# A change to a kernel

A Trainium2 kernel in raw Bass. Each change is traced through the code before it is run; then its result is given, and at the end why.

## The inputs

The reference program's inputs, by name, type and shape:

~~~text
x: float32 [8, 256, 128]
ctx_1024: float32 [8, 64, 128]
L0_attn_W_Q: float32 [16, 64, 128]
L0_attn_W_K: float32 [16, 64, 128]
L0_attn_W_V: float32 [16, 64, 128]
L0_attn_W_O: float32 [16, 128, 64]
L0_xattn_Wq: float32 [128, 128]
L0_xattn_bq: float32 [128]
L0_xattn_Wk: float32 [128, 128]
L0_xattn_bk: float32 [128]
L0_xattn_Wv: float32 [128, 128]
L0_xattn_bv: float32 [128]
L0_xattn_Wo: float32 [128, 128]
L0_xattn_bo: float32 [128]
L0_ffn_router_w: float32 [128, 14]
L0_ffn_rms_w: float32 [14, 128]
L0_ffn_w1: float32 [14, 128, 256]
L0_ffn_w2: float32 [14, 256, 128]
L0_ffn_rms_w_s: float32 [2, 128]
L0_ffn_w1_s: float32 [2, 128, 256]
L0_ffn_w2_s: float32 [2, 256, 128]
L1_attn_W_q: float32 [512, 128]
L1_attn_W_k: float32 [512, 128]
L1_attn_W_v: float32 [128, 128]
L1_attn_W_alpha_w: float32 [512, 128]
L1_attn_W_alpha_b: float32 [512]
L1_attn_W_o: float32 [128, 128]
L1_xattn_Wq: float32 [128, 128]
L1_ffn_router_w: float32 [64, 128]
L1_ffn_e_bias: float32 [64]
L1_ffn_Wg: float32 [64, 128, 64]
L1_ffn_Wu: float32 [64, 128, 64]
L1_ffn_Wd: float32 [64, 64, 128]
L1_ffn_SWg: float32 [128, 128]
L1_ffn_SWu: float32 [128, 128]
L1_ffn_SWd: float32 [128, 128]
~~~

## The kernel

This version passes the check below. Parts that the changes do not touch are left out, as marked.

~~~python
import math
from contextlib import ExitStack
import numpy as np
import concourse.bass as bass
from concourse import mybir
from concourse.alu_op_type import AluOpType as ALU
ACT = mybir.ActivationFunctionType
AX = mybir.AxisListType
F32 = mybir.dt.float32
F32R = mybir.dt.float32r
I32 = mybir.dt.int32
U32 = mybir.dt.uint32
ds = bass.ds
B, S, D = 8, 256, 128
# ... lines 15 to 18 left out
NC_ = N // CH
# ... lines 20 to 32 left out
def decoder_program(nc, a, out):
# ... lines 34 to 90 left out
    with ctx:
        PS = ctx.enter_context(nc.psum_tensor("PS", [128, 8 * CH], F32))
        def bank(n, w=CH, k=1):
            return PS[:, n * CH:n * CH + (k - 1) * CH + w]
# ... lines 95 to 98 left out
        ident = sb("ident", [128, 128])
# ... lines 100 to 374 left out
        def ln_transpose(pe, n, c, src=None, ready=None):
            for t in tiles(c):
                pe.wait_ge(sem(ready or "ln_x"), t + 1 if ready else T * n + t + 1)
                last = pe.transpose(ln_bank(n, c)[:, t % 4 * 128:t % 4 * 128 + 128], (src or X)[:, t, :], ident[:, :])
            last.then_inc(sem("ln_T"), 1)
# ... lines 380 to 406 left out
        def in_turn(first, second, behind):
            for c in range(NC_ + behind):
                if c < NC_:
                    first(c)
                if c >= behind:
                    second(c - behind)
        @block.sync
        def _(sp):
# ... lines 415 to 479 left out
            sp.wait_ge(sem("x_added"), NC_ + NC_)
# ... lines 481 to 520 left out
        def _(pool):
            pool.memset(ident[:, :], 0.0).then_inc(sem("zeroed"), 1)
# ... lines 523 to 529 left out
            pool.affine_select(out=ident[:, :], in_=ident[:, :], compare_op=ALU.not_equal, fill=1.0,
# ... lines 531 to 659 left out
            pool.wait_ge(sem("x_added"), NC_ + NC_)
# ... lines 661 to 717 left out
        def _(act):
# ... lines 719 to 760 left out
            in_turn(lambda c: ln_norm(act, 0, c), lambda c: ln_hi(act, 0, c), 1)
# ... lines 762 to 779 left out
            in_turn(norm_and_scale, scaled_T, 1)
# ... lines 781 to 915 left out
                act.wait_ge(sem("e_pe"), c + 1)
                act.activation(PE_T[:, c * CH:c * CH + CH], bank(c)[0:64, :], ACT.Copy).then_inc(sem("e_act"), 1)
            in_turn(lambda c: ln_norm(act, 4, c), lambda c: ln_hi(act, 4, c), 1)
# ... lines 919 to 979 left out
        def _(dve):
            dve.wait_ge(sem("consts"), 7)
            dve.memset(sel2[:, 64:72].bitcast(F32), 0.0)
            dve.tensor_tensor(sel2[:, 0:64], ident[:, 0:64], ident[:, 64:128], ALU.add).then_inc(sem("sel2_done"), 1)
            dve.tensor_reduce(halfones[:, :], ident[:, :].rearrange("p (a c) -> p a c", a=2), AX.X, ALU.add).then_inc(sem("halves"), 1)
# ... lines 985 to 1106 left out
                dve.tensor_tensor(x, x, bank(b), ALU.add).then_inc(sem("x_added"), 1)
# ... lines 1108 to 1111 left out
                dve.wait_ge(sem("x_added"), c + 1)
# ... lines 1113 to 1263 left out
            dve.tensor_tensor(sel32[:, :], ident[0:64, 0:32], ident[0:64, 32:64], ALU.add).then_inc(sem("sel32_done"), 1)
# ... lines 1265 to 1445 left out
                dve.wait_ge(sem("e_pe"), NC_ + c + 1)
                add_bank(c, 4 + c)
                dve.wait_ge(sem("x_added"), NC_ + c + 1)
# ... lines 1449 to 1541 left out
        def _(pe):
# ... lines 1543 to 1592 left out
            def transposes(g, k):
# ... lines 1594 to 1596 left out
                for h in range(2):
                    for j, c in enumerate((h * 128, 256 + h * 256, 384 + h * 256)):
                        last = pe.transpose(bank(4 + h)[:, j * 128:j * 128 + 128], P[:, slot, c:c + 128], ident[:, :])
# ... lines 1600 to 1645 left out
            in_turn(lambda c: ln_transpose(pe, 0, c), project_query, 2)
# ... lines 1647 to 1657 left out
                pe.wait_ge(sem("x_added"), c + 1)
# ... lines 1659 to 1662 left out
            in_turn(lambda c: ln_transpose(pe, 1, c, XS, "xs_done"), gate_logits, 1)
            def residual():
                for t in range(T):
                    pe.matmul(bank(t // 4)[:, t % 4 * 128:t % 4 * 128 + 128], X[:, t, :], ident[:, :],
# ... lines 1667 to 1704 left out
            def gather_T(j):
# ... lines 1706 to 1710 left out
                pe.transpose(slot_xT, XG[j % RING][:, :], ident[:, :]).then_inc(sem("xt_ready"), 1)
# ... lines 1712 to 1718 left out
            def hidden_T(j):
# ... lines 1720 to 1722 left out
                pe.transpose(slot_hT[:, 0:128], hS[j % 2][:, 0:128], ident[:, :])
                pe.transpose(slot_hT[:, 128:256], hS[j % 2][:, 128:256], ident[:, :]).then_inc(sem("ht_ready"), 1)
# ... lines 1725 to 1740 left out
            for i in range(NT + 3):
# ... lines 1742 to 1751 left out
                if 2 <= i < 2 + NC_:
                    pe.wait_ge(sem("sums_out"), i - 1)
                    for t in tiles(i - 2):
                        last = pe.transpose(bank(i - 2)[:, t % 4 * 128:t % 4 * 128 + 128], OT[:, t * 128:t * 128 + 128], ident[:, :])
# ... lines 1756 to 1769 left out
            def pair_sum(b):
# ... lines 1771 to 1774 left out
                for n, y in enumerate((X, GA, GB)):
                    last = pe.matmul(sum2(b), ident[:, :], y[:, 2 * b:2 * b + 2, :].rearrange("p t d -> p (t d)"), start=n == 0, stop=n == 2)
                last.then_inc(sem("y_sum"), 1)
            def pair_T(b):
# ... lines 1779 to 1781 left out
                for t in pair(b):
                    last = pe.transpose(part(XT2, t), X[:, t, :], ident[:, :])
# ... lines 1784 to 1797 left out
            def decays_T(q, dst):
                pe.wait_ge(sem("log_sum"), 2 * q + 2)
                for r in range(2):
                    for n, c in ((0, S), (1, 0)):
                        last = pe.transpose(dst[0:32, c + r * 128:c + r * 128 + 128], ABs[:, q, r, n, :, :].rearrange("p b h -> p (b h)"), ident[:, :])
# ... lines 1803 to 1823 left out
            token_products(T - 2)
            def inputs_out(g, h):
                if g in (0, 4):
                    pe.wait_ge(sem("wu_done"), g // 4 + 1)
                if g:
                    pe.wait_ge(sem("diff_done"), 2 * g - 1 + h)
                for n in range(4):
                    last = pe.matmul(state_input(h)[:, n * S:n * S + S], dsel[g % 4][:, 4 * h + n, :], WUr[g // 4][:, 1, :], start=True, stop=True)
                last.then_inc(sem("u_bc"), 1)
            def weights_out(g, h, first=False):
                if first:
                    if h:
                        pe.wait_ge(sem("w0_out"), 1)
                elif 2 * g + h >= 1:
                    pe.wait_ge(sem("scan2_done"), 2 * g + h)
                else:
                    pe.wait_ge(sem("w0_out"), 2)
                for n in range(4):
                    last = pe.matmul(FW[:, n * S:n * S + S], dsel[g % 4][:, 4 * h + n, :], WUr[g // 4][:, 0, :], start=True, stop=True)
                last.then_inc(sem("w_bc"), 1)
            def states_product(g):
                pe.wait_ge(sem("scan1_done"), 2 * g + 2)
                if g >= 2:
                    pe.wait_ge(sem("y_out"), g - 1)
                for r in range(2):
                    y = y_bank(g)[:, r * 128:r * 128 + 128]
                    pe.matmul(y, ident[:, :], X[:, 2 * g + r, :], start=r == 0, stop=False, skip_group_check=True)
                    for h in range(H1):
                        last = pe.matmul(y, r0b[g % 2][:, h * S + r * 128:h * S + r * 128 + 128], wo1[:, :],
                                         start=False, stop=False, skip_group_check=True)
                last.then_inc(sem("y0_done"), 1)
            def floors_product(g):
                pe.wait_ge(sem("scan2_done"), 2 * g + 2)
                for r in range(2):
                    y = y_bank(g)[:, r * 128:r * 128 + 128]
                    for h in range(H1):
                        last = pe.matmul(y, rb[g % 2][:, h * S + r * 128:h * S + r * 128 + 128], wo1e[:, :],
                                         start=False, stop=h == H1 - 1, skip_group_check=True)
                last.then_inc(sem("y1_done"), 1)
            pe.wait_ge(sem("dsel_done"), 4)
            pe.wait_ge(sem("wu_done"), 1)
            pe.wait_ge(sem("ln_x"), T * 3)
            pe.wait_ge(sem("ab_in"), 1)
            weights_out(0, 0, first=True)
            token_products(T - 1)
            weights_out(0, 1, first=True)
            pe.wait_ge(sem("vp_done"), 2 * B)
            pe.wait_ge(sem("qs_done"), T)
            inputs_out(0, 0)
            pe.wait_ge(sem("z_pos"), T)
            inputs_out(0, 1)
            for g in range(B):
                if g == 1:
                    pe.wait_ge(sem("pr_done"), T)
                    decays_T(1, bank(3))
                if g == 2:
                    pe.wait_ge(sem("ab_in"), 2)
                if g:
                    weights_out(g - 1, 0)
                    states_product(g - 1)
                if g + 1 < B:
                    inputs_out(g + 1, 0)
                if g:
                    weights_out(g - 1, 1)
                if g + 1 < B:
                    inputs_out(g + 1, 1)
                if g >= 2:
                    floors_product(g - 2)
            weights_out(B - 1, 0)
            states_product(B - 1)
            weights_out(B - 1, 1)
            floors_product(B - 2)
            floors_product(B - 1)
            pe.wait_ge(sem("diff_done"), 2 * B)
            pe.wait_ge(sem("scan2_done"), 2 * B)
            pe.wait_ge(sem("y_out"), B)
            def context_scores(c):
                pe.wait_ge(sem("ln_hi"), turn(3, c) + 1)
                for t in tiles(c):
                    b = t // 2
# ... lines 1904 to 1910 stand in the diff
                if t % 4 == 3:
                    last.then_inc(sem("e_pe"), 1)
            for t in range(T):
                pe.wait_ge(sem("e_act"), 2 + t // 4 + 1)
                last = pe.matmul(bank(4 + t // 4)[:, t % 4 * 128:t % 4 * 128 + 128], PE_T[:, t * 128:t * 128 + 128], vE[:, t // 2, :],
                                 start=True, stop=True)
                if t % 4 == 3:
                    last.then_inc(sem("e_pe"), 1)
            def router_logits(c):
                cc = slice(c * CH, c * CH + CH)
                pe.wait_ge(sem("ln_lo"), NC_ + B + c + 1)
                mm3(bank(4 + c), (wr1h[:, :], wr1l[:, :]), (XTh[:, cc], XTl[:, cc])).then_inc(sem("router_T"), 1)
            def logits_by_token(h):
                pe.wait_ge(sem("router_out"), 2 * h + 2)
                for t in range(8 * h, 8 * h + 8):
                    last = pe.transpose(bank(4 + h)[:, t % 8 * E1:t % 8 * E1 + E1], FL[:, t * 128:t * 128 + 128], ident[0:64, 0:64])
                last.then_inc(sem("logits_T"), 1)
            def router_step(c):
# ... lines 1929 to 1934 stand in the diff
                pe.wait_ge(sem("sh_hl"), on("sh_hl", c + 1))
                mm3(bank(c), (wshh[:, 256:384], wshl[:, 256:384]), (FHH[:, c % 2, :], FHL[:, c % 2, :]),
                    start=False, skip=True).then_inc(sem("sh_down"), 1)
            def gate_product(k):
                s, c = k // 4 % 4, k % 4
                return (W3h[s][:, 0:128], W3l[s][:, 0:128]), (XTh[:, c * CH:c * CH + CH], XTl[:, c * CH:c * CH + CH])
            def up_product(k):
                s, c = k // 4 % 4, k % 4
                return (W3h[s][:, 128:256], W3l[s][:, 128:256]), (XTh[:, c * CH:c * CH + CH], XTl[:, c * CH:c * CH + CH])
            def early_unit(k):
                if k % 4 == 0:
                    pe.wait_ge(sem(f"w3_in{k // 4}"), 16)
                pe.wait_ge(sem("f_exp"), 2)
                pe.wait_ge(sem("fg_done"), k + 2)
                mm3(bank(4), *gate_product(k)).then_inc(sem("g_ready"), 1)
                pe.wait_ge(sem("ft_done"), k + 2)
                mm3(bank(5 if k < 14 else 6), *up_product(k)).then_inc(sem("fu_ready"), 1)
            for c in range(NC_):
                cc = slice(c * CH, c * CH + CH)
                if c:
                    pe.wait_ge(sem("sh_sg"), on("sh_sg", c))
                mm3(bank(6), (wshh[:, 0:128], wshl[:, 0:128]), (XTh[:, cc], XTl[:, cc])).then_inc(sem("sh_g"), 1)
                if c:
                    pe.wait_ge(sem("sh_h"), on("sh_h", c))
                mm3(bank(7), (wshh[:, 128:256], wshl[:, 128:256]), (XTh[:, cc], XTl[:, cc])).then_inc(sem("sh_u"), 1)
                for k in EARLY[c]:
                    early_unit(k)
                if c:
                    shared_down(c - 1)
            shared_down(NC_ - 1)
            pe.wait_ge(sem("sh_h"), on("sh_h", NC_))
            pe.wait_ge(sem("ft_done"), 14 + 2)
            for t in range(T):
                pe.wait_ge(sem("gates_split"), 1 + t // 8)
                last = pe.transpose(bank(GATE_BANKS[t // 4])[:, t % 4 * 128:t % 4 * 128 + 128], GI1[:, t, :].bitcast(F32), ident[:, :])
                if t % 4 == 3:
                    last.then_inc(sem("gates_T"), 1)
            def coef_back(c):
                if c >= 2:
                    pe.wait_ge(sem("coef_T"), c - 1)
                for t in tiles(c):
                    last = pe.transpose(bank(4 + c % 2 * 2)[0:64, t % 4 * 128:t % 4 * 128 + 128], FM[:, t, :], ident[:, :])
                last.then_inc(sem("gates_T"), 1)
            def f_down(U, k):
                s, c = (k - 3) // 4 % 4, (k - 3) % 4
                pe.wait_ge(sem("fhl_done"), U)
                mm3(bank(c), (W3h[s][:, 256:384], W3l[s][:, 256:384]), (FHH[:, (k - 3) % 4, :], FHL[:, (k - 3) % 4, :]),
                    start=False, skip=True).then_inc(sem("fdown_done"), 1)
            def gate_weights(k):
                s, c = k // 4, k % 4
                if k < 4:
                    pe.wait_ge(sem("gates_out"), k + 1)
                if k >= 2:
                    pe.wait_ge(sem("fh_done"), k)
                pe.matmul(bank(GATE_BANKS[k % 2]), fsel[s][:, :, :].rearrange("p e i -> p (e i)"), SELT1[:, c * CH:c * CH + CH],
                          start=True, stop=True).then_inc(sem("fgb_ready"), 1)
            pe.wait_ge(sem("f_sel"), 4)
            for k in range(16):
                gate_weights(k)
                if k == 1:
                    pe.wait_ge(sem("gates_out"), NC_)
                    pe.wait_ge(sem("f_step"), F_STEPS)
                    coef_back(0)
                    coef_back(1)
                if k >= 3:
                    f_down(k, k)
                if k in (2, 3):
                    coef_back(k)
                if k + 1 in EARLY_LATE:
                    pe.wait_ge(sem("coef_T"), NC_)
                    early_unit(EARLY_LATE[k + 1])
            def expert_unit(i, k):
                U, s = i * 16 + k, k // 4
                if k % 4 == 0:
                    pe.wait_ge(sem(f"w3_in{s}"), i * 16 + 16)
                pe.wait_ge(sem("fg_done"), U + 1)
                mm3(bank(4 + k % 2), *gate_product(k)).then_inc(sem("g_ready"), 1)
                pe.wait_ge(sem("fh_done"), U)
                mm3(bank(6 + k % 2), *up_product(k)).then_inc(sem("fu_ready"), 1)
                f_down(U, k)
# ... lines 2015 to 2021 left out
            for t in range(T):
                pe.wait_ge(sem("sums_out"), NC_ + t // 4 + 1)
                last = pe.transpose(bank(4 + t // 4)[:, t % 4 * 128:t % 4 * 128 + 128], OT1[:, t * 128:t * 128 + 128], ident[:, :])
# ... lines 2025 to 2032 left out
    both = lambda n: np.concatenate([v["L0_ffn_" + n + "_s"], v["L0_ffn_" + n]])
# ... lines 2034 to 2061 left out
~~~

## The check

Each version is built for the chip and then run in the instruction-level simulator with its race detector on. The run must end, and the outputs must be finite and agree with the reference within bounds. A version can fail by a data race, a semaphore race, a deadlock, NaN or inf, wrong values, a read of memory that it has not written, or a refusal by the build. The simulator fills memory that was never written with NaN and refuses most reads of bytes that still belong to an earlier tile. The race detector takes semaphore waits and drains, with what follows from them, as order. Queue order serves between TensorE's matmuls and transposes, except in the row-tile case below; on another engine it does not order a compute instruction's write after an earlier compute instruction's read, whatever the distance. It also counts as data races, when nothing orders them, two engines on one PSUM bank and 32-partition quadrant, reads included; two matmuls from different row tiles of one tiling mode into one bank and quadrant; and two Pool instructions in which different Q7 cores both read or both write the same 16 partitions, the cores being counted from each operand's start partition. A wait on an engine's compute instruction covers its earlier compute instructions. Most reads of SBUF or PSUM bytes last written under another tensor's name are refused, padding included.

## Change 1, to the kernel above

~~~diff
--- before.py
+++ after.py
@@ -1904,7 +1904,18 @@
                     last = pe.matmul(bank(4 + t // 8)[:, t % 8 * SC:t % 8 * SC + SC], XTf[:, t * 128:t * 128 + 128],
                                      KK[:, b * SC:b * SC + SC], start=True, stop=True)
                 last.then_inc(sem("es_ready"), 1)
-            in_turn(lambda c: ln_transpose(pe, 3, c), context_scores, 1)
+            def keep_clock(n):
+                for _ in range(n):
+                    pe.matmul(bank(7)[:, 0:128], ident[:, :], ident[:, :], start=True, stop=True)
+            for c in range(2):
+                ln_transpose(pe, 3, c)
+            keep_clock(10)
+            context_scores(0)
+            for c in range(2, NC_):
+                ln_transpose(pe, 3, c)
+                context_scores(c - 1)
+            context_scores(NC_ - 1)
+            keep_clock(20)
             for t in range(T):
                 pe.wait_ge(sem("e_prob"), t // 8 + 1)
                 last = pe.transpose(bank(t // 4)[0:64, t % 4 * 128:t % 4 * 128 + 128], SE[:, t, :], ident[:, :])
@@ -1929,6 +1940,7 @@
                 router_logits(c)
                 if c % 2:
                     logits_by_token(c // 2)
+            keep_clock(5)
             in_turn(lambda c: ln_transpose(pe, 4, c), router_step, 2)
             residual()
             def shared_down(c):
~~~

### Trace

1. The diff, hunk by hunk.
 - Hunk one adds `keep_clock(n)`: n fp32 matmuls of `ident` by `ident` into `bank(7)[:, 0:128]`, with no wait and no increment.
 - It also replaces `in_turn(lambda c: ln_transpose(pe, 3, c), context_scores, 1)` by written-out loops, with `keep_clock(10)` after two transposes and `keep_clock(20)` after the last scores.
 - Hunk two adds `keep_clock(5)` after `def router_step`, before `in_turn(lambda c: ln_transpose(pe, 4, c), router_step, 2)`.
 - Only PSUM bank 7 and `ident` gain accesses. No semaphore, shape or allocation changes.

2. Does the unrolled loop keep the old order?
 - `in_turn` with behind=1 runs `c in range(NC_ + 1)`. The code takes token tiles four to a bank and T is 16 (`turn` and e_pe use t // 4), so NC_ is 4.
 - Old order: T0; T1, S0; T2, S1; T3, S2; S3.
 - New order: T0, T1, fillers, S0; c=2 gives T2, S1; c=3 gives T3, S2; then S3.
 - The sequence is equal, and every wait inside `ln_transpose` and `context_scores` goes with its call. No wait was lost and no cycle is added, since the fillers wait on nothing.

3. Is the filler a legal instruction?
 - The output is 128 fp32 columns, 512 bytes, inside one 2 KiB bank. Both operands are SBUF fp32 [128, 128], and all 128 partitions are used.
 - `residual` already gives `ident[:, :]` as one operand, and `pair_sum` gives it as the other.
 - The bytes of `ident` come from the Pool memset and `affine_select`, long before; PE has used it for every `ln_transpose` since n=0, so its readiness was met earlier on this queue. No later writer of `ident` is printed.
 - With start=True the result is the identity, finite. The operands are legal and written.

4. Does `keep_clock(10)` meet an older user of bank 7?
 - Just above stand `pe.wait_ge(sem("diff_done"), 2 * B)`, `pe.wait_ge(sem("scan2_done"), 2 * B)` and `pe.wait_ge(sem("y_out"), B)`, B=8.
 - The printed readers' counters for `state_input`, `FW` and `y_bank` are thereby at their last values, 16, 16 and 8, before any filler.
 - What remains is `ln_bank(3, c)`, whose definition is left out. Were it to include bank 7 for c of 0 or 1, ten fillers would spoil a transpose; the printed lines do not show it. This place is left open rather than judged.

5. Does a filler break an open accumulation group through the has_written bits?
 - The Trainium skill's PSUM page says a first matmul of a group clears the bits of the whole 2 KiB bank in the quadrants it writes.
 - The floors groups end with `stop=h == H1 - 1`, all issued before. `context_scores` writes `bank(4 + t // 8)`, which is bank 4 for t 0..7 and bank 5 for t 8..15, with start=True, stop=True.
 - Bank 7 has no open group among the printed lines at the first two calls.

6. Does `keep_clock(20)` meet a reader?
 - It follows `context_scores(3)`, which begins with `pe.wait_ge(sem("ln_hi"), turn(3, c) + 1)` for c=3. That semaphore is raised by ACT, after `ln_norm` on the same engine. Whether some other reader of `ln_bank` trails it is not printed.
 - The scores are in banks 4 and 5, read elsewhere for e_prob; bank 7 is not among them.
 - Next come transposes of SE into `bank(t // 4)[0:64, ...]`, banks 0 to 3, then the products into `bank(4 + t // 4)`. For t=12..15 that is bank 7, written after the fillers. Both are full-row TensorE instructions, where queue order serves, and start=True overwrites.
 - So the twenty fillers leave no value behind in bank 7.

7. What lies directly before `keep_clock(5)` on the PE queue?
 - The loop `for t in range(T)`: wait e_act at `2 + t // 4 + 1`, matmul into `bank(4 + t // 4)[:, t % 4 * 128:...]`, and at t % 4 == 3 `last.then_inc(sem("e_pe"), 1)`.
 - First trip, t=0: bank 4 columns 0..127. Middle, t=7: bank 5 columns 384..511, e_pe goes to 6. t=12: bank 7 columns 0..127. Last, t=15: bank 7 columns 384..511, e_pe goes from 7 to 8.
 - After that only the `def`s of `router_logits`, `logits_by_token` and `router_step` follow, which issue nothing. The five fillers therefore come right behind the t=15 matmul, with no wait between.

8. Who reads bank 7 after e_pe reaches 8?
 - DVE: `dve.wait_ge(sem("e_pe"), NC_ + c + 1)` then `add_bank(c, 4 + c)`. For c=3 the wait is for 8 and the bank is 4 + 3 = 7.
 - The add is `dve.tensor_tensor(x, x, bank(b), ALU.add).then_inc(sem("x_added"), 1)`, reading the bank into X; the head of `add_bank` is left out, yet this increment matches `dve.wait_ge(sem("x_added"), NC_ + c + 1)` behind the call.
 - The same increment that lets DVE start also precedes the fillers on PE. DVE reads bank 7 columns 0..511 while PE writes columns 0..127 of it in all four quadrants.

9. Could any wait make PE hold until that read is over?
 - `keep_clock` holds no `wait_ge`. The last wait on PE is `sem("e_act")` at 2 + 3 + 1 = 6, raised by ACT copying PE_T, before the t=12 matmul itself, so it says nothing of the DVE add.
 - In the passing order the next PE instruction was `ln_transpose(pe, 4, 0)`, which waits on `ln_x` at T*4 + 1, and bank 7 is next written in `router_logits(3)` after `ln_lo`. Those waits come behind the fillers now.
 - No line closes the question. It is a write after read, and a PE write against a DVE read in one bank and quadrant, unordered. The skill's PSUM page says such overlap is not arbitrated and raises a collision.

10. What else would it do?
 - Tile t=12's context output would likely be replaced by the identity before the add, since five matmuls follow at once: X[:, 12, :] would gain ones on its diagonal. The values would be finite but wrong.
 - That consequence stands behind the unordered pair, which the detector meets whatever the timing.

11. Weighing. The loop rewrite and the operands hold; `keep_clock(10)` and `keep_clock(20)` rest partly on the unprinted `ln_bank`. The certain fault is `keep_clock(5)` against `add_bank(3, 7)`: nothing orders the two on any schedule. Wrong values in token tile 12 rank second, as a result of the same pair. The forecast is a data race on PSUM bank 7.

Verdict before the run: it fails with a data race (chance of passing: 3 in 100).

### Result

The version failed with a data race.

~~~text
PsumBankConflict: PSUM bank conflict (core 0): DVE READ(PS) and the earlier PE WRITE(PS) both use PSUM bank 7, partitions 0-31, and nothing orders them: the earlier instruction is PE instruction #3028 and engine DVE is only synchronized with PE instructions through #3023.
Prior Instruction I-8546 :  PE Matmult out=[dt.float32@PS_set+3584:[[4096, 128], [1, 128]]] in=[dt.float32@ident_set:[[128, 128], [1, 128]], dt.float32@ident_set:[[128, 128], [1, 128]]] start_tensor_calc=True stop_tensor_calc=True tile_size=(128, 128) tile_position=(0, 0) 
Current Instruction I-4601 : DVE TensorTensor wait:S[e_pe]>=8 out=[dt.float32@Xp_set+1792:[[2304, 128], [1, 512]]] in=[dt.float32@Xp_set+1792:[[2304, 128], [1, 512]], dt.float32@PS_set+3584:[[4096, 128], [1, 512]]] op=AluOpType.add  update:S[x_added]++1
~~~

## Trying a fix

Steps 7 to 9 found it: PE #3028 is the fifth filler of `keep_clock(5)`, while DVE's `e_pe` >= 8 covers PE only through #3023. These fillers need a bank with finished readers: in bank 0, `e_act` >= 6 covers ACT's copy, and no wait is added that could deadlock.

~~~diff
--- before.py
+++ after.py
@@ -1905,7 +1905,7 @@
                                      KK[:, b * SC:b * SC + SC], start=True, stop=True)
                 last.then_inc(sem("es_ready"), 1)
-            def keep_clock(n):
+            def keep_clock(n, b=7):
                 for _ in range(n):
-                    pe.matmul(bank(7)[:, 0:128], ident[:, :], ident[:, :], start=True, stop=True)
+                    pe.matmul(bank(b)[:, 0:128], ident[:, :], ident[:, :], start=True, stop=True)
             for c in range(2):
                 ln_transpose(pe, 3, c)
@@ -1941,5 +1941,5 @@
                 if c % 2:
                     logits_by_token(c // 2)
-            keep_clock(5)
+            keep_clock(5, 0)
             in_turn(lambda c: ln_transpose(pe, 4, c), router_step, 2)
             residual()
~~~

The last five fillers leave bank 7 to the DVE add. PE already holds `e_act` at 6, so ACT's reads of banks 0 to 3 are over, and later PE writes follow in queue order. The risk is a left-out reader of bank 0, above all on partitions 64-127, or a transpose bank shared with the ten and twenty fillers in bank 7. A full-bank reader would already have met the SE transposes, so passing is likely. Chance of passing: 87 in 100.

The patched version passed the check.

The run confirms that DVE's add of bank 7 is ordered against every PE write once these fillers go to bank 0; the patched version was not run on a chip. The patch cures the fault. It gives up neither the five fillers nor their place on the queue, and adds no wait. That no unordered reader of bank 0 remains was an inference, since many lines are left out; the pass bears it out for the check only.

## Why change 1 failed

The deciding rule is the check's: two engines may not use one bank and quadrant unordered. The Trainium skill's PSUM page gives it for the chip, where such overlap raises `PSUM_COLLISION` and readers mostly get wrong data. Before the change, PE's next instruction waited on `ln_x` at 65; which bank the transpose behind that wait writes is left out, and the printed lines do not show that the wait covers the add of bank 7. A chip would be harmed: a collision, or the identity added to X at tile 12 if the fillers finish first (not run).

The trace in hindsight. The cause was reached. Steps 7 to 9 decided it.

Step 6 is false in "Both are full-row TensorE instructions": `PE_T` is filled from `bank(c)[0:64, :]`, so the product contracts over 64 partitions, not 128. The patched version keeps `keep_clock(20)` in bank 7, so the check found no fault in that order.

Steps 4 and 6 left `ln_bank` open, its body being left out; step 9's "bank 7 is next written in `router_logits(3)`" leaned on it too. Step 6's ACT source for `ln_hi` is a guess from its call. The patched version keeps `keep_clock(10)` in bank 7, which settles step 4's doubt for the check only.

Step 9 is false in placing the last wait "before the t=12 matmul itself": the loop waits at every t, so the last one, also for 6, stands before the t=15 matmul; the conclusion is unchanged. Step 2's claim that `turn` uses t // 4 has no printed support, its definition being left out. Step 10's wrong values were not run; the patched version no longer has that pair.

To carry over. When filler matmuls without waits are added on PE, list the other engines' accesses to the bank and quadrants that they write. Each must be ordered before the fillers by what PE has already waited for, or after them by an increment that covers the fillers, and the fillers must not overwrite a value that is still to be read. An increment raised before the fillers does not cover them.
